# Sharing the score-stage token statistics between the Scalar and Vector engines, with a fourth input buffer

A Trainium2 kernel in raw Bass, reviewed for correctness before it was run.

## The reference

~~~python
import numpy as np
import jax
import jax.numpy as jnp
def _softmax(x, axis=-1):
    return jax.nn.softmax(x, axis=axis)
def _gelu(x):
    return jax.nn.gelu(x, approximate=True)
def _silu(x):
    return jax.nn.silu(x)
def _sigmoid(x):
    return jax.nn.sigmoid(x)
def _layernorm(x, axis=-1, eps=1e-05):
    m = jnp.mean(x, axis=axis, keepdims=True)
    v = jnp.var(x, axis=axis, keepdims=True)
    return (x - m) / jnp.sqrt(v + eps)
def _scatter_add(tgt, idx, src, axis=0):
    return tgt.at[idx].add(src)
def _segment_sum(src, seg, n):
    return jax.ops.segment_sum(src, seg, n)
kernel_name = 'mk_audio_tower_d1_tok_audfeat768_r4_43c7cb'
def setup_inputs(seed: int=0):
    np.random.seed(seed)
    _w = jnp.asarray
    def _rec_inputs():
        import jax
        import jax.numpy as jnp
        _rk = jax.random.key(seed)
        x = -0.000183583 + 0.999963 * jax.random.normal(jax.random.fold_in(_rk, 1), (64, 256, 192), jnp.float32)
        return x
    x = _rec_inputs()
    def _L0_tok_setup():
        import jax, jax.numpy as jnp
        import numpy as np
        KEEP_RATIO = 0.7
        LN_EPS = 1e-05
        key = jax.random.key(seed)
        k1, k2 = jax.random.split(key)
        B, N, D = (16, 2048, 192)
        x = jax.random.normal(k1, (B, N, D), dtype=jnp.float32)
        gamma = jnp.ones((D,), dtype=jnp.float32)
        beta = jnp.zeros((D,), dtype=jnp.float32)
        w = jax.random.normal(k2, (D,), dtype=jnp.float32) * (1.0 / np.sqrt(D))
        b = jnp.zeros((1,), dtype=jnp.float32)
        return {'x': x, 'gamma': gamma, 'beta': beta, 'w': w, 'b': b}
    _L0_tok_all = _L0_tok_setup()
    _L0_tok_in = {k: v for k, v in _L0_tok_all.items() if k in ('gamma', 'beta', 'w', 'b')}
    del _L0_tok_all
    def _L0_attn_setup():
        import jax, jax.numpy as jnp
        import numpy as np
        NH, DK, DV, D = (8, 64, 64, 192)
        DECAY = 0.95
        WRITE_STRENGTH = 0.1
        key = jax.random.key(seed)
        ks = jax.random.split(key, 6)
        s = 0.02
        return {'x': jax.random.normal(ks[0], (4, 1024, D), dtype=jnp.float32), 'w_key': jax.random.normal(ks[1], (NH * DK, D), dtype=jnp.float32) * s, 'w_value': jax.random.normal(ks[2], (NH * DV, D), dtype=jnp.float32) * s, 'w_query': jax.random.normal(ks[3], (NH * DK, D), dtype=jnp.float32) * s, 'w_gate': jax.random.normal(ks[4], (NH, D), dtype=jnp.float32) * s, 'w_out': jax.random.normal(ks[5], (D, NH * DV), dtype=jnp.float32) * s}
    _L0_attn_all = _L0_attn_setup()
    _L0_attn_in = {k: v for k, v in _L0_attn_all.items() if k in ('w_key', 'w_value', 'w_query', 'w_gate', 'w_out')}
    del _L0_attn_all
    def _L0_ffn_setup():
        import jax, jax.numpy as jnp
        import numpy as np
        DIM = 192
        HID = 128
        E = 16
        G = 8
        TOPK_G = 4
        TOPK_E = 4
        SCALE = 2.5
        B, S = (2, 512)
        key = jax.random.key(seed)
        ks = jax.random.split(key, 9)
        init = lambda k, shape: jax.random.normal(k, shape, dtype=jnp.float32) * 0.02
        z = lambda shape: jnp.zeros(shape, jnp.float32)
        return {'x': jax.random.normal(ks[0], (B, S, DIM), dtype=jnp.float32), 'gate_w': init(ks[1], (DIM, E)), 'gate_b': z((E,)), 'bias': z((E,)), 'Wu': init(ks[2], (E, DIM, HID)), 'bu': z((E, HID)), 'Wg': init(ks[3], (E, DIM, HID)), 'bg': z((E, HID)), 'Wd': init(ks[4], (E, HID, DIM)), 'bd': z((E, DIM)), 'sWu': init(ks[5], (DIM, HID)), 'sbu': z((HID,)), 'sWg': init(ks[6], (DIM, HID)), 'sbg': z((HID,)), 'sWd': init(ks[7], (HID, DIM)), 'sbd': z((DIM,))}
    _L0_ffn_all = _L0_ffn_setup()
    _L0_ffn_in = {k: v for k, v in _L0_ffn_all.items() if k in ('gate_w', 'gate_b', 'bias', 'Wu', 'bu', 'Wg', 'bg', 'Wd', 'bd', 'sWu', 'sbu', 'sWg', 'sbg', 'sWd', 'sbd')}
    del _L0_ffn_all
    return {'x': x, 'L0_tok_gamma': _L0_tok_in['gamma'], 'L0_tok_beta': _L0_tok_in['beta'], 'L0_tok_w': _L0_tok_in['w'], 'L0_tok_b': _L0_tok_in['b'], 'L0_attn_w_key': _L0_attn_in['w_key'], 'L0_attn_w_value': _L0_attn_in['w_value'], 'L0_attn_w_query': _L0_attn_in['w_query'], 'L0_attn_w_gate': _L0_attn_in['w_gate'], 'L0_attn_w_out': _L0_attn_in['w_out'], 'L0_ffn_gate_w': _L0_ffn_in['gate_w'], 'L0_ffn_gate_b': _L0_ffn_in['gate_b'], 'L0_ffn_bias': _L0_ffn_in['bias'], 'L0_ffn_Wu': _L0_ffn_in['Wu'], 'L0_ffn_bu': _L0_ffn_in['bu'], 'L0_ffn_Wg': _L0_ffn_in['Wg'], 'L0_ffn_bg': _L0_ffn_in['bg'], 'L0_ffn_Wd': _L0_ffn_in['Wd'], 'L0_ffn_bd': _L0_ffn_in['bd'], 'L0_ffn_sWu': _L0_ffn_in['sWu'], 'L0_ffn_sbu': _L0_ffn_in['sbu'], 'L0_ffn_sWg': _L0_ffn_in['sWg'], 'L0_ffn_sbg': _L0_ffn_in['sbg'], 'L0_ffn_sWd': _L0_ffn_in['sWd'], 'L0_ffn_sbd': _L0_ffn_in['sbd']}
def reference(x, L0_tok_gamma, L0_tok_beta, L0_tok_w, L0_tok_b, L0_attn_w_key, L0_attn_w_value, L0_attn_w_query, L0_attn_w_gate, L0_attn_w_out, L0_ffn_gate_w, L0_ffn_gate_b, L0_ffn_bias, L0_ffn_Wu, L0_ffn_bu, L0_ffn_Wg, L0_ffn_bg, L0_ffn_Wd, L0_ffn_bd, L0_ffn_sWu, L0_ffn_sbu, L0_ffn_sWg, L0_ffn_sbg, L0_ffn_sWd, L0_ffn_sbd):
    import jax
    import jax.numpy as jnp
    def _L0_tok_ref(x, gamma, beta, w, b):
        import jax, jax.numpy as jnp
        import numpy as np
        KEEP_RATIO = 0.7
        LN_EPS = 1e-05
        B, N, D = x.shape
        mu = jnp.mean(x, axis=-1, keepdims=True)
        var = jnp.mean(jnp.square(x - mu), axis=-1, keepdims=True)
        xn = (x - mu) * jax.lax.rsqrt(var + LN_EPS) * gamma + beta
        scores = jnp.einsum('bnd,d->bn', xn, w) + b[0]
        k = int(N * KEEP_RATIO)
        _, idx = jax.lax.top_k(scores, k)
        x_kept = jnp.take_along_axis(x, idx[..., None], axis=1)
        return x_kept
    def _L0_attn_ref(x, w_key, w_value, w_query, w_gate, w_out):
        import jax, jax.numpy as jnp
        import numpy as np
        NH, DK, DV, D = (8, 64, 64, 192)
        DECAY = 0.95
        WRITE_STRENGTH = 0.1
        B, S, _ = x.shape
        k = (x @ w_key.T).reshape(B, S, NH, DK)
        v = (x @ w_value.T).reshape(B, S, NH, DV)
        q = (x @ w_query.T).reshape(B, S, NH, DK)
        gate = jax.nn.sigmoid(x @ w_gate.T)
        k0 = k[0]
        v0 = v[0]
        g0 = gate[0]
        def step(fw, inp):
            q_t, k0_t, v0_t, g0_t = inp
            retrieved = jnp.einsum('bhk,hkv->bhv', q_t, fw)
            write = (WRITE_STRENGTH * g0_t)[:, None, None] * (k0_t[:, :, None] * v0_t[:, None, :])
            fw_new = DECAY * fw + jax.lax.stop_gradient(write)
            return (fw_new, retrieved)
        fw0 = jnp.zeros((NH, DK, DV), dtype=x.dtype)
        inputs = (q.transpose(1, 0, 2, 3), k0, v0, g0)
        _, retrieved = jax.lax.scan(step, fw0, inputs)
        retrieved = retrieved.transpose(1, 0, 2, 3).reshape(B, S, NH * DV)
        return x + retrieved @ w_out.T
    def _L0_ffn_ref(x, gate_w, gate_b, bias, Wu, bu, Wg, bg, Wd, bd, sWu, sbu, sWg, sbg, sWd, sbd):
        import jax, jax.numpy as jnp
        import numpy as np
        DIM = 192
        HID = 128
        E = 16
        G = 8
        TOPK_G = 4
        TOPK_E = 4
        SCALE = 2.5
        B, S = (2, 512)
        orig_shape = x.shape
        xt = x.reshape(-1, DIM)
        T = xt.shape[0]
        scores = jax.nn.softmax(xt @ gate_w + gate_b, axis=-1)
        orig_scores = jax.lax.stop_gradient(scores)
        s = scores + bias[None, :]
        s3 = s.reshape(T, G, E // G)
        group_scores = jax.lax.top_k(s3, 2)[0].sum(-1)
        gidx = jax.lax.top_k(group_scores, TOPK_G)[1]
        gmask = jnp.any(jnp.arange(G)[None, None, :] == gidx[:, :, None], axis=1)
        s_masked = jnp.where(gmask[:, :, None], s3, -jnp.inf).reshape(T, E)
        _, idx = jax.lax.top_k(s_masked, TOPK_E)
        w = jnp.take_along_axis(orig_scores, idx, axis=1) * SCALE
        w_full = jnp.zeros((T, E), xt.dtype).at[jnp.arange(T)[:, None], idx].add(w)
        up = jax.nn.silu(jnp.einsum('td,edh->teh', xt, Wu) + bu)
        gt = jnp.einsum('td,edh->teh', xt, Wg) + bg
        act = up * gt * w_full[:, :, None]
        y = jnp.einsum('teh,ehd->td', act, Wd) + w_full @ bd
        sh = jax.nn.silu(xt @ sWu + sbu) * (xt @ sWg + sbg)
        y = y + sh @ sWd + sbd
        return y.reshape(orig_shape)
    h = _L0_tok_ref(x, L0_tok_gamma, L0_tok_beta, L0_tok_w, L0_tok_b)
    h = h + _L0_attn_ref(_layernorm(h, axis=-1), L0_attn_w_key, L0_attn_w_value, L0_attn_w_query, L0_attn_w_gate, L0_attn_w_out)
    h = h + _L0_ffn_ref(_layernorm(h, axis=-1), L0_ffn_gate_w, L0_ffn_gate_b, L0_ffn_bias, L0_ffn_Wu, L0_ffn_bu, L0_ffn_Wg, L0_ffn_bg, L0_ffn_Wd, L0_ffn_bd, L0_ffn_sWu, L0_ffn_sbu, L0_ffn_sWg, L0_ffn_sbg, L0_ffn_sWd, L0_ffn_sbd)
    return h
_drawn_inputs = setup_inputs
def setup_inputs(seed=0):
    import zlib
    import numpy as np
    out = dict(_drawn_inputs(seed))
    spreads = {'L0_tok_gamma': (1.0, 0.2),
     'L0_tok_beta': (0.0, 0.1),
     'L0_ffn_gate_b': (0.0, 0.8),
     'L0_ffn_bias': (0.0, 0.371),
     'L0_ffn_bu': (0.0, 0.8),
     'L0_ffn_bg': (0.0, 0.8),
     'L0_ffn_bd': (0.0, 2.0),
     'L0_ffn_sbu': (0.0, 0.8),
     'L0_ffn_sbg': (0.0, 0.8),
     'L0_ffn_sbd': (0.0, 2.0)}
    factors = {'L0_attn_w_key': 7.778,
     'L0_attn_w_value': 7.169,
     'L0_attn_w_query': 7.139,
     'L0_attn_w_gate': 8.0,
     'L0_attn_w_out': 7.12,
     'L0_ffn_gate_w': 6.096,
     'L0_ffn_Wu': 8.0,
     'L0_ffn_Wg': 8.0,
     'L0_ffn_Wd': 8.0,
     'L0_ffn_sWu': 8.0,
     'L0_ffn_sWg': 8.0,
     'L0_ffn_sWd': 8.0}
    for name, (base, spread) in spreads.items():
        noise = np.random.default_rng([zlib.crc32(name.encode()), seed]).standard_normal(out[name].shape)
        drawn = base * np.exp(spread * noise) if base else spread * noise
        out[name] = jnp.asarray(drawn.astype(out[name].dtype))
    for name, factor in factors.items():
        out[name] = (out[name] * factor).astype(out[name].dtype)
    return out
~~~

## The kernel before

This version passed the check below.

Parts that the change does not touch are left out, as marked.

~~~python
from contextlib import ExitStack
import concourse.bass as bass
from concourse import mybir
B, N, D = 64, 256, 192
KEEP = int(N * 0.7)
STEPS = KEEP + KEEP % 2
TILES = STEPS // 2
TPC = 5
CHUNKS = TILES // TPC
CS = 2 * TPC
NH, DK = 8, 64
E, G, HID = 16, 8, 128
TOP = 4
SCALE = 2.5
EPS = 1e-5
DECAY, WRITE = 0.95, 0.1
HD = D // 2
R = CS * NH
CT = TPC * 128
HT = CT // 2
ROUNDS = (STEPS + 7) // 8
XC = 8
XCHUNKS = 128 // XC
XBUF = 3
GROUPS = ((0, 64), (64, 96), (96, 112), (112, 128))
S0 = STEPS // 2
TOK = TILES * 128
BLK = 256
BT2 = BLK // 128
ROOM = TOK + BLK
BLOCKS = (TOK * TOP - E) // BLK + E
BLOCKS += -BLOCKS % 4
ROWLEN = D + E + 1
AHEAD = 4
WAW = 2 * 2 * HID
def tower(nc, a, out):
    f32, u32, i32, bf16 = mybir.dt.float32, mybir.dt.uint32, mybir.dt.int32, mybir.dt.bfloat16
    ALU, ACT, AX = mybir.AluOpType, mybir.ActivationFunctionType, mybir.AxisListType
    es = ExitStack()
    with es:
        sb = lambda name, shape, dt=f32: es.enter_context(nc.sbuf_tensor(name, shape, dt))
        pb = lambda name, p, n: es.enter_context(nc.psum_tensor(name, [p, n], f32))
        sem = lambda name: es.enter_context(nc.semaphore(name))
# ... lines 44 to 67 left out
        rb = sb("rb", [128, E])
        iota = sb("iota", [128, E])
        causal = sb("causal", [R, CS])
        tdecay = sb("tdecay", [128, TPC])
        kv = sb("kv", [128, 4 * STEPS * NH])
        AT = kv[0:HD, 0:2 * STEPS * NH].rearrange("p (c n) -> p c n", c=2)
        BT = kv[0:HD, 2 * STEPS * NH:4 * STEPS * NH].rearrange("p (c n) -> p c n", c=2)
        W = sb("W", [HD, 2, D])
        taken = [0]
        def in_kv(p, n):
            lo = taken[0]
            taken[0] += n
            assert taken[0] <= 4 * STEPS * NH
            return kv[0:p, lo:lo + n]
        mhalf = sb("mhalf", [128, 128])
        xin = h[:, 0:XBUF * XC * D].rearrange("p (i n) -> p i n", i=XBUF)
        xst = h[:, TILES * D - 128 * 6:TILES * D].rearrange("p (n k) -> p n k", k=6)
        xmean = in_kv(128, 128)
        xscr = in_kv(128, D)
        xdot = in_kv(128, 128)
        xtmp = in_kv(128, 128)
        xvar = in_kv(128, 128)
        xrs = in_kv(128, 128)
        gam = in_kv(128, D)
        bet = in_kv(128, D)
        tw = in_kv(128, D)
        gamw = in_kv(128, D)
        tb = sb("tb", [128, 1])
        tcon = sb("tcon", [128, 1])
        tcon2 = sb("tcon2", [128, 1])
        sc = in_kv(B, 2 * N).rearrange("p (k n) -> p k n", k=2)
        top = [sb(f"top{u}", [B, 8]) for u in range(2)]
        idx = sb("idx", [B, ROUNDS * 8], u32)
        rowbase = sb("rowbase", [B, 1])
        rowi = sb("rowi", [B, ROUNDS * 8], u32)
        odd = sb("odd", [B, TILES], u32)
        gidx = sb("gidx", [128, TILES + 2 * TPC], u32)
        kidx = sb("kidx", [S0, 2], u32)
        kone = sb("kone", [S0, 2, 1], u32)
        used = [XBUF * XC * D]
        def in_h(p, x, y):
            lo = used[0]
            used[0] += x * y
            assert used[0] <= TILES * D - 128 * 6
            return h[0:p, lo:lo + x * y].rearrange("p (x y) -> p x y", x=x)
        wk, wq, wv, woT = (in_h(128, 4, D) for _ in range(4))
        wgt = sb("wgt", [HD, 2, NH])
        wgtb = in_h(HD, 2, NH * HD).rearrange("p c (k d) -> p c k d", k=NH)
        Gm, Hm = (in_h(HD, 2, NH * D).rearrange("p c (k d) -> p c k d", k=NH) for _ in range(2))
        x0 = in_h(S0, 2, D)
        x0st = sb("x0st", [S0, 2, 6])
        x0mv = sb("x0mv", [S0, 2, 2])
        x0r = sb("x0r", [S0, 2])
        x0n = in_h(S0, 2, D)
        x0T = sb("x0T", [HD, 2, STEPS])
# ... lines 123 to 136 left out
        P = sb("P", [R, CT])
# ... lines 138 to 173 left out
        xb = [in_kv(128, BT2 * ROWLEN).rearrange("p (t n) -> p t n", t=BT2) for u in range(4)]
        wac = [in_kv(HD, WAW) for u in range(2)]
        wdc = [in_kv(HID, D) for u in range(2)]
        xT = [in_kv(HD, 2 * BLK).rearrange("p (k n) -> p k n", k=2) for u in range(2)]
        sub = [in_kv(HID, BLK) for u in range(2)]
        acb = [in_kv(HID, BLK) for u in range(2)]
        yb = [rows[u % 2][:, :, :].rearrange("p j n -> p (j n)")[:, (u // 2) * BT2 * D:(u // 2 + 1) * BT2 * D]
              .rearrange("p (t n) -> p t n", t=BT2) for u in range(4)]
        wcur = [sb(f"wcur{u}", [128, BT2]) for u in range(4)]
        dest = [sb(f"dest{u}", [128, BT2]) for u in range(4)]
        dcur = [sb(f"dcur{u}", [128, BT2], u32) for u in range(4)]
        bcur = [sb(f"bcur{u}", [128, 2]) for u in range(4)]
        YW = 2 * TPC * D
        yin = [wall[:, u * YW:(u + 1) * YW].rearrange("p (q j n) -> p q j n", q=2, j=TPC) for u in range(2)]
        fin = hin
        X = [pb("X0", 128, 512), pb("X1", 128, 512)]
        O = [pb("O0", 128, 512), pb("O1", 128, 512)]
        U = [pb("U0", 128, 512), pb("U1", 128, 512)]
        V = [pb("V0", 128, 512), pb("V1", 128, 512)]
        score_d = nc.dram_tensor("score_d", [128, 128], f32, kind="Internal").ap()
        lists = nc.dram_tensor("lists", [E * ROOM + BLK + 4 * 128, ROWLEN], f32, kind="Internal").ap()
        yk = [nc.dram_tensor(f"yk{q}", [TOK + BLK, D], f32, kind="Internal").ap() for q in range(2)]
        row0_d = nc.dram_tensor("row0_d", [1, STEPS], u32, kind="Internal").ap()
        names = """firsts weights x_loaded0 x_loaded1 x_loaded2 x_used""".split()
        names += """stats_done mean_half mean_ready gamw_ready tcon_ready fold_ready var_ready rstd_ready mhalf_ready
            score_ready score_out score_in top8 top8i top8r rowi_ready odd_ready odd_moved""".split()
        names += """row0_out kidx_in kone_ready x0_in x0_stats x0_mv x0_rstd0 x0_rstd x0_norm x0_tp x0_copied
            wgtb_ready gh_mm gh_copied at_mm at_copied gate_mm gate_ready bt_scaled""".split()
        names += "fills pad_ready pads table tables_set zero_ready zeroed".split()
        names += "gath0 gath1 scat0 scat1 xl0 xl1 xl2 xl3 ysc0 ysc1 ysc2 ysc3 yl0 yl1 st0 st1".split()
        names += "fin_done0 fin_done1 pair_done0 pair_done1 tail_mult".split()
        per_chunk = dict(
            gcur_done=1, st_a=1, st_b=1, mv_a=1, mv_b=1, sd_a=1, sd_b=1, rs_a=1, rs_b=1, shift_a=1, shift_b=1,
            xn_a=1, xn_b=1, tp_a=TPC, tp_b=TPC, xT_a=TPC, xT_b=TPC, hx_done=1,
            abT_done=1, ab_tp=1, ab_done=1, s_mm=2, P_done=2, o_mm=3, h1_done=2, w_mm=1, W_done=1,
            lgT_mm=2, lgT_done=2, lg_tp=1, mx_done=1, sub_done=1, ex_done=1, sum_done=1, inv_done=1, prob_done=1,
            sel_done=1, gs_done=1, g8_done=1, gi_done=1, ghit_done=1, gm_done=1, pen_done=1, msk_done=1, e8_done=1,
            ei_done=1, ehit_done=1, picked_done=1, wf_done=1,
            pos_mm=1, row_done=1, carry_done=1, prod_done=1, slots_done=1,
            wT_tp=1, wT_done=1, up_mm=2, su_done=2, ac_done=2, y_mm=3, h_done=1)
        per_block = dict(b_tp=1, b_xT=1, b_wa=1, b_wd=1, b_cur=1, b_up=1, b_su=1, b_ac=1, b_down=1, b_y=1)
        names += list(per_chunk) + list(per_block)
        s = {n: sem(n) for n in names}
        def reach(name, m, k=None):
            per = {**per_chunk, **per_block}[name]
            return per * (m + AHEAD) + (per if k is None else k)
        def wait(eng, name, m, k=None):
            eng.wait_ge(s[name], reach(name, m, k))
        def wait_reg(eng, name, m, k=None):
            wait_alone(eng, s[name], reach(name, m, k))
        def wait_alone(eng, what, count):
            register = eng.to_reg(count)
            eng.wait_ge(s["weights"], NLOAD)
            eng.wait_ge(what, register)
        def pipeline(eng, first, second, third):
# ... lines 229 to 245 left out
        def resident(c):
            return h[:, bass.ds(c * (TPC * D), TPC * D)].rearrange("p (j d) -> p j d", d=D)
        ATT, SHA = (O[0], O[1], X[0]), (V[0], V[1], O[1])
        def tile_out(banks, j):
            return banks[j // 2][:, (j % 2) * D:(j % 2 + 1) * D]
        def _bc(ap, pos, n):
            shape = list(ap.shape)
            u = ap.unsqueeze(pos)
            shape.insert(pos, n)
            return u.to_broadcast(shape)
        loads = []
        SCAT = 16 * TPC * TOP
        CREDIT = SCAT // 2
        YSC = 16 * BT2
        block = es.enter_context(nc.Block())
        @block.sync
        def _(sp):
            def load(dst, src):
                sp.dma_start(dst, src).then_inc(s["weights"], 16)
                loads.append(1)
            def xload(i):
                sp.dma_start(xin[:, i % XBUF, :], a["x"].rearrange("b (u n) d -> (b u) (n d)", u=2)
                             [:, i * XC * D:(i + 1) * XC * D]).then_inc(s[f"x_loaded{i % XBUF}"], 16)
            row = lambda v, p: v.rearrange("(a n) -> a n", a=1).to_broadcast([p, v.shape[0]])
            for dst, src in ((gam, a["L0_tok_gamma"]), (tw, a["L0_tok_w"]), (bet, a["L0_tok_beta"]), (tb, a["L0_tok_b"])):
                sp.dma_start(dst[:, :], row(src, 128)).then_inc(s["firsts"], 16)
            for i in range(XBUF):
                xload(i)
            wav = wa.rearrange("p (e m c n) -> p m c e n", e=E, m=2, c=2)
            weights = [
                (ident[:, :], a["c_ident"]),
                (rowbase[:, :], a["c_rowbase"]),
                (wk[:, :, :], a["L0_attn_w_key"].rearrange("(c p) d -> p c d", p=128)),
                (wq[:, :, :], a["L0_attn_w_query"].rearrange("(c p) d -> p c d", p=128)),
                (wv[:, :, :], a["L0_attn_w_value"].rearrange("(c p) d -> p c d", p=128)),
                (woT[:, :, :], a["L0_attn_w_out"].rearrange("(c p) d -> p c d", p=128)),
                (wgt[:, :, :], a["L0_attn_w_gate"].rearrange("(c p) k -> p c k", p=HD)),
# ... lines 283 to 309 left out
            for i in range(XBUF, XCHUNKS):
                sp.wait_ge(s["x_used"], i - XBUF + 1)
                xload(i)
                for dst, src in weights[(i - XBUF) * share:(i - XBUF + 1) * share]:
# ... lines 314 to 358 left out
            def store(c, u, last=False):
                for half in range(2):
# ... lines 361 to 364 left out
                    else:
                        dst = outp[:, bass.ds(c * (CS * D), CS * D)].rearrange("b (j w d) -> b j w d", w=2, d=D)[:, :, half, :] \
                            if not last else out[:, c * CS:c * CS + CS - 1:2, :]
                        sp.dma_start(dst, src).then_inc(s[f"st{u}"], 16)
            load_y(0, 0)
# ... lines 370 to 373 left out
                    load_y(2 * it + u, u)
                    store(2 * it - 2 + u, u)
            for u in range(2):
                sp.wait_ge(s[f"fin_done{u}"], CHUNKS // 2)
                store(CHUNKS - 2 + u, u, last=(u == 1))
            for u in range(2):
                sp.wait_ge(s[f"st{u}"], 32 * (CHUNKS // 2))
        NLOAD = 16 * len(loads)
        @block.gpsimd
        def _(pool):
            for name, per in {**per_chunk, **per_block}.items():
                pool.sem_inc(s[name], AHEAD * per)
            nc.gpsimd.memset(mhalf[:, :], -0.5).then_inc(s["mhalf_ready"], 1)
            pool.wait_ge(s["mhalf_ready"], 1)
            for g, (lo, hi) in enumerate(GROUPS):
                pool.wait_ge(s["var_ready"], g + 1)
                nc.gpsimd.tensor_tensor(xrs[:, lo:hi], xvar[:, lo:hi], mhalf[:, lo:hi], ALU.pow)\
                    .then_inc(s["rstd_ready"], 1)
            pool.wait_ge(s["weights"], NLOAD)
            xrows = a["x"].rearrange("b n d -> (b n) d")
            pool.wait_ge(s["kone_ready"], 1)
            for i in range(2):
                pool.indirect_dma_start(out=x0[:, i, :], out_offset=None, in_=xrows,
                                        in_offset=bass.IndirectOffsetOnAxis(ap=kone[:, i, :], axis=0))\
                                            .then_inc(s["x0_in"], 16)
            pool.wait_ge(s["x0_mv"], 1)
            nc.gpsimd.tensor_scalar(x0r[:, :], x0mv[:, :, 1], EPS, None, ALU.add).then_inc(s["x0_rstd0"], 1)
            pool.wait_ge(s["x0_rstd0"], 1)
            nc.gpsimd.tensor_tensor(x0r[:, :], x0r[:, :], mhalf[0:S0, 0:2], ALU.pow).then_inc(s["x0_rstd"], 1)
            def gather(u):
                for j in range(TPC):
                    pool.indirect_dma_start(out=hin[u][:, j, :], out_offset=None, in_=xrows,
                                            in_offset=bass.IndirectOffsetOnAxis(ap=gcur[u][:, j:j + 1], axis=0))\
                                                .then_inc(s[f"gath{u}"], 16)
            pool.wait_ge(s["pad_ready"], 2)
            for u in range(2):
                pool.dma_start(lists[E * ROOM + 128 * u:E * ROOM + 128 * u + 128, :], pad[:, u, :])\
                    .then_inc(s[f"scat{u}"], CREDIT)
            for r in range(4):
                lo = E * ROOM + BLK + 128 * r
                pool.dma_start(lists[lo:lo + 128, :], pad[:, 0, :]).then_inc(s[f"ysc{r}"], YSC)
            def scatter(c, u):
                wait_reg(pool, "xn_b", c)
                wait_reg(pool, "slots_done", c)
                for k in range(TOP):
                    for j in range(TPC):
                        pool.indirect_dma_start(out=lists, out_offset=bass.IndirectOffsetOnAxis(ap=slots[u][:, j, k:k + 1], axis=0),
                                                in_=rows[u][:, j, :], in_offset=None).then_inc(s[f"scat{u}"], 16)
            for c in range(3):
                wait(pool, "gcur_done", c)
                if c == 2:
                    wait(pool, "hx_done", 0)
                gather(c % 2)
            with pool.Fori(0, CHUNKS // 2 - 1) as i:
                for u in range(2):
                    c = 2 * i + u
                    wait_reg(pool, "hx_done", c + 1)
                    wait_reg(pool, "gcur_done", c + 3)
                    gather(1 - u)
                    scatter(c, u)
            for u in range(2):
                scatter(CHUNKS - 2 + u, u)
            pool.wait_ge(s["zeroed"], 16 * 2 * (CHUNKS + 1))
            with pool.Fori(0, BLOCKS // 4) as i:
                for r in range(4):
                    wait_reg(pool, "b_y", 4 * i + r)
                    wait_alone(pool, s[f"ysc{(r + 2) % 4}"], YSC * (i + (2 if r >= 2 else 1)))
                    for t in range(BT2):
                        pool.indirect_dma_start(out=yk[r % 2], out_offset=bass.IndirectOffsetOnAxis(ap=dcur[r][:, t:t + 1], axis=0),
                                                in_=yb[r][:, t, :], in_offset=None, compute_op=ALU.add)\
                                                    .then_inc(s[f"ysc{r}"], 16)
        @block.vector
        def _(dve):
            v = nc.vector
            dve.wait_ge(s["firsts"], 64)
            v.tensor_tensor(gamw[:, :], gam[:, :], tw[:, :], ALU.mult).then_inc(s["gamw_ready"], 1)
            v.scalar_tensor_tensor(out=xscr[:, :], in0=bet[:, :], scalar=1.0, in1=tw[:, :], op0=ALU.mult, op1=ALU.mult,
                                   accum_out=tcon[:, :]).then_inc(s["tcon_ready"], 1)
            v.memset(pad[:, :, 0:D + E], 0.0).then_inc(s["pad_ready"], 1)
            v.memset(zero[:, :], 0.0).then_inc(s["zero_ready"], 1)
            v.memset(W[:, :, :], 0.0).then_inc(s["fills"], 1)
            v.memset(picked[:, :], 0.0).then_inc(s["fills"], 1)
            v.memset(wT[:, :], 1.0).then_inc(s["fills"], 1)
            v.memset(ones[:, :], 1.0).then_inc(s["fills"], 1)
            v.memset(one1[:, :], 1.0).then_inc(s["fills"], 1)
            v.memset(epsc[:, :], EPS).then_inc(s["fills"], 1)
            v.memset(gidx[:, TILES:], 0).then_inc(s["fills"], 1)
            dve.wait_ge(s["tcon_ready"], 1)
            v.tensor_tensor(tcon2[:, :], tcon[:, :], tb[:, :], ALU.add).then_inc(s["tcon_ready"], 1)
            dve.wait_ge(s["gamw_ready"], 1)
            def fold(g, r):
                v.tensor_tensor(xtmp[:, r], xst[:, r, 1], xst[:, r, 4], ALU.subtract).then_inc(s["fold_ready"], 1)
                v.tensor_tensor(xvar[:, r], xst[:, r, 2], xst[:, r, 5], ALU.add).then_inc(s["fold_ready"], 1)
                dve.wait_ge(s["fold_ready"], 4 * g + 2)
                v.tensor_tensor(xtmp[:, r], xtmp[:, r], xtmp[:, r], ALU.mult).then_inc(s["fold_ready"], 1)
                v.tensor_scalar(xvar[:, r], xvar[:, r], 1.0 / D, EPS, ALU.mult, ALU.add).then_inc(s["fold_ready"], 1)
                dve.wait_ge(s["fold_ready"], 4 * g + 4)
                v.scalar_tensor_tensor(out=xvar[:, r], in0=xtmp[:, r], scalar=0.25, in1=xvar[:, r], op0=ALU.mult, op1=ALU.add)\
                    .then_inc(s["var_ready"], 1)
            for i in range(XCHUNKS):
                dve.wait_ge(s[f"x_loaded{i % XBUF}"], 16 * (i // XBUF + 1))
                for k in range(XC):
                    xt = xin[:, i % XBUF, k * D:(k + 1) * D]
                    last = v.bn_stats(xst[:, i * XC + k, :], xt)
                last.then_inc(s["stats_done"], 1)
                r = slice(i * XC, (i + 1) * XC)
                dve.wait_ge(s["stats_done"], i + 1)
                v.tensor_tensor(xtmp[:, r], xst[:, r, 1], xst[:, r, 4], ALU.add).then_inc(s["mean_half"], 1)
                dve.wait_ge(s["mean_half"], i + 1)
                v.tensor_scalar(xmean[:, r], xtmp[:, r], 0.5, None, ALU.mult).then_inc(s["mean_ready"], 1)
                dve.wait_ge(s["mean_ready"], i + 1)
                for k in range(XC):
                    xt = xin[:, i % XBUF, k * D:(k + 1) * D]
                    n = i * XC + k
                    last = v.scalar_tensor_tensor(out=xt, in0=xt, scalar=xmean[:, n:n + 1], in1=gamw[:, :],
                                                  op0=ALU.subtract, op1=ALU.mult, accum_out=xdot[:, n:n + 1])
                last.then_inc(s["x_used"], 1)
                for g, (lo, hi) in enumerate(GROUPS):
                    if hi == (i + 1) * XC:
                        fold(g, slice(lo, hi))
            dve.wait_ge(s["rstd_ready"], len(GROUPS))
            dve.wait_ge(s["var_ready"], len(GROUPS))
            folds = 4 * len(GROUPS)
            v.tensor_tensor(xtmp[:, :], xrs[:, :], xrs[:, :], ALU.mult).then_inc(s["fold_ready"], 1)
            dve.wait_ge(s["fold_ready"], folds + 1)
            v.tensor_tensor(xtmp[:, :], xtmp[:, :], xvar[:, :], ALU.mult).then_inc(s["fold_ready"], 1)
            dve.wait_ge(s["fold_ready"], folds + 2)
            v.tensor_scalar(xtmp[:, :], xtmp[:, :], -0.5, 1.5, ALU.mult, ALU.add).then_inc(s["fold_ready"], 1)
            dve.wait_ge(s["x_used"], XCHUNKS)
            v.tensor_tensor(xdot[:, :], xdot[:, :], xrs[:, :], ALU.mult).then_inc(s["fold_ready"], 1)
            dve.wait_ge(s["fold_ready"], folds + 4)
            v.tensor_tensor(xdot[:, :], xdot[:, :], xtmp[:, :], ALU.mult).then_inc(s["fold_ready"], 1)
            dve.wait_ge(s["fold_ready"], folds + 5)
            dve.wait_ge(s["tcon_ready"], 2)
            v.tensor_scalar(xdot[:, :], xdot[:, :], tcon2[:, :], None, ALU.add).then_inc(s["score_ready"], 1)
            dve.wait_ge(s["weights"], NLOAD)
            v.tensor_copy(carry[:, :], base[:, :]).then_inc(s["fills"], 1)
            v.tensor_copy(pad[:, :, D + E], spare[:, :]).then_inc(s["pad_ready"], 1)
# ... lines 512 to 525 left out
            dve.wait_ge(s["top8i"], ROUNDS)
            v.tensor_scalar(rowi[:, :], idx[:, :], rowbase[:, :], None, ALU.add).then_inc(s["rowi_ready"], 1)
            dve.wait_ge(s["rowi_ready"], 1)
            v.tensor_copy(gidx[0:64, 0:TILES], rowi[:, 0:STEPS:2])
# ... lines 530 to 545 left out
            for hh in range(NH):
                dve.wait_ge(s["gate_ready"], hh + 1)
                v.tensor_tensor(gate[:, :], gate[:, :], wdec[:, :], ALU.mult).then_inc(s["bt_scaled"], 1)
                dve.wait_ge(s["bt_scaled"], 3 * hh + 1)
                dve.wait_ge(s["at_mm"], 4 * hh + 4)
                for c in range(2):
                    dst = BT[:, c, :].rearrange("p (s k) -> p s k", k=NH)[:, :, hh]
                    v.tensor_tensor(dst, (V[c])[0:HD, 0:STEPS], gate[:, :], ALU.mult).then_inc(s["bt_scaled"], 1)
            def norm(hc, n, c):
                for j in range(TPC):
# ... lines 556 to 561 left out
                wait(dve, "sd_" + n, c)
                wait(dve, "hx_done" if n == "a" else "xn_b", c - 1)
                v.reciprocal(rs[n][:, :], sd[n][:, :]).then_inc(s["rs_" + n], 1)
                wait(dve, "rs_" + n, c)
# ... lines 566 to 573 left out
            def mask(c):
                for k in range(2):
# ... lines 576 to 578 left out
                    v.tensor_tensor(dst, U[k][0:R, 0:HT].rearrange("p (t b) -> p t b", b=64),
                                    _bc(causal[:, k * TPC:(k + 1) * TPC], 2, 64), ALU.mult).then_inc(s["P_done"], 1)
            def attend(c, tiles):
                wait(dve, "hx_done", c)
# ... lines 583 to 588 left out
            def advance(c):
# ... lines 590 to 593 left out
                v.scalar_tensor_tensor(out=Wf, in0=Wf, scalar=DECAY ** CS, in1=O[1][0:HD, 0:2 * D],
                                       op0=ALU.mult, op1=ALU.add).then_inc(s["W_done"], 1)
            pk = picked[:, 0:TPC * E].rearrange("p (j e) -> p j e", e=E)
            def choose(i, u, meanwhile):
# ... lines 598 to 601 left out
                wait(dve, "mx_done", c)
                v.tensor_tensor(lg[:, :, :], logits, _bc(mx[:, :], 2, E), ALU.subtract).then_inc(s["sub_done"], 1)
                meanwhile()
                wait(dve, "ex_done", c)
# ... lines 606 to 633 left out
                wait(dve, "gm_done", c)
                v.tensor_scalar(gm[:, :, :], gm[:, :, :], -1.0, 1.0e30, ALU.add, ALU.mult).then_inc(s["pen_done"], 1)
                wait(dve, "pen_done", c)
                for w in range(2):
# ... lines 638 to 655 left out
            def place(i, u):
# ... lines 657 to 659 left out
                v.scalar_tensor_tensor(out=rows[u][:, :, D:D + E], in0=pk, scalar=SCALE,
                                       in1=prob[:, :, :], op0=ALU.mult, op1=ALU.mult).then_inc(s["wf_done"], 1)
                flat = prod[:, :, :].rearrange("p j (e k) -> p (j e) k", k=TOP)
                hflat = hit[:, :, :].rearrange("p j (e k) -> p (j e) k", k=TOP)
# ... lines 664 to 678 left out
            def shared_product(c):
                for k in range(2):
                    wait(dve, "su_done", c, k + 1)
                    v.scalar_tensor_tensor(out=ac[:, k, :], in0=V[k][:, 0:HT], scalar=bg[:, E:E + 1], in1=su[:, k, :],
                                           op0=ALU.add, op1=ALU.mult).then_inc(s["ac_done"], 1)
            def shared_out(c):
                hc = resident(c)
# ... lines 686 to 754 left out
            def product(i, r):
# ... lines 756 to 759 left out
                v.scalar_tensor_tensor(out=acb[r % 2][:, :], in0=U[r % 2][:, BLK:2 * BLK], scalar=bcur[r][:, 1:2],
                                       in1=sub[r % 2][:, :], op0=ALU.add, op1=ALU.mult).then_inc(s["b_ac"], 1)
            def scaled(i, r):
                b = 4 * i + r
# ... lines 764 to 766 left out
                for t in range(BT2):
                    last = v.tensor_scalar(yb[r][:, t, :], O[r % 2][:, t * D:(t + 1) * D], wcur[r][:, t:t + 1], None, ALU.mult)
                last.then_inc(s["b_y"], 1)
            pipeline(dve, prepare, product, scaled)
# ... lines 771 to 773 left out
                dve.wait_ge(s[f"yl{u}"], 32 * it)
                v.tensor_tensor(fin[u][:, :, :], yin[u][:, 0, :, :], h[:, bass.ds(c * (TPC * D), TPC * D)].rearrange("p (j d) -> p j d", d=D),
                                ALU.add).then_inc(s[f"pair_done{u}"], 1)
                dve.wait_ge(s[f"pair_done{u}"], it)
                v.tensor_tensor(fin[u][:, :, :], fin[u][:, :, :], yin[u][:, 1, :, :], ALU.add)\
                    .then_inc(s[f"fin_done{u}"], 1)
            dve.wait_ge(s["gath0"], 16 * TPC * (CHUNKS // 2 + 1))
            for u in range(2):
                finish(u, u, 1, True)
            with dve.Fori(2, CHUNKS // 2 + 1) as it:
                for u in range(2):
                    finish(2 * it - 2 + u, u, it, False)
        @block.scalar
        def _(act):
            ac_ = nc.scalar
            act.wait_ge(s["weights"], NLOAD)
            for m, dst in enumerate((Gm, Hm)):
                for hh in range(NH):
                    n = m * NH + hh
                    act.wait_ge(s["gh_mm"], n + 1)
                    ac_.activation(dst[:, :, hh, :], O[n % 2][0:HD, 0:2 * D].rearrange("p (c d) -> p c d", c=2), ACT.Copy)\
                        .then_inc(s["gh_copied"], 1)
            for c in range(2):
                last = ac_.activation(wgtb[:, c, :, :], _bc(wgt[:, c, :], 2, HD), ACT.Copy)
            last.then_inc(s["wgtb_ready"], 1)
            act.wait_ge(s["odd_moved"], 16)
            act.wait_ge(s["kone_ready"], 1)
            for u in range(2):
                ac_.activation(gcur[u][:, :], gidx[:, u * TPC:(u + 1) * TPC], ACT.Copy).then_inc(s["gcur_done"], 1)
            for i in range(2):
                act.wait_ge(s["x0_tp"], i + 1)
                ac_.activation(x0T[:, :, i:STEPS:2], X[i][0:HD, 0:256].rearrange("p (c t) -> p c t", c=2)[:, :, 0:S0], ACT.Copy)\
                    .then_inc(s["x0_copied"], 1)
            for hh in range(NH):
                act.wait_ge(s["gate_mm"], hh + 1)
                if hh:
                    act.wait_ge(s["bt_scaled"], 3 * hh)
                ac_.activation(gate[:, :], O[0][0:HD, 0:STEPS], ACT.Sigmoid).then_inc(s["gate_ready"], 1)
                for c in range(2):
                    act.wait_ge(s["at_mm"], 4 * hh + c + 1)
                    dst = AT[:, c, :].rearrange("p (s k) -> p s k", k=NH)[:, :, hh]
                    ac_.activation(dst, U[c][0:HD, 0:STEPS], ACT.Copy).then_inc(s["at_copied"], 1)
            act.wait_ge(s["bt_scaled"], 3 * NH)
            act.wait_ge(s["at_copied"], 2 * NH)
            def spread(n, c):
                wait(act, "mv_" + n, c)
                ac_.activation(sd[n][:, :], mv[n][:, :, 1], ACT.Sqrt, bias=epsc[:, :]).then_inc(s["sd_" + n], 1)
            def apply(dst, src, scale, n):
                for j in range(TPC):
                    last = ac_.activation(dst[:, j, 0:D], src[:, j, :], ACT.Identity, scale=scale[:, j:j + 1], bias=shift[n][:, j:j + 1])
# ... lines 824 to 832 left out
            def experts_rows(i, u):
                c = 2 * i + u
                scaled, scattered = act.to_reg(reach("shift_b", c)), act.to_reg(SCAT * i + CREDIT)
                act.wait_ge(s["weights"], NLOAD)
                act.wait_ge(s["shift_b"], scaled)
                act.wait_ge(s[f"scat{u}"], scattered)
                apply(rows[u], resident(c), rs["b"], "b").then_inc(s["xn_b"], 1)
            def evac_T(n, c, beside=lambda j: None):
                for j in range(TPC):
                    wait(act, "tp_" + n, c, j + 1)
                    ac_.activation(xnT[n][:, :, j * 128:(j + 1) * 128], X[j % 2][0:HD, 0:256].rearrange("p (c t) -> p c t", c=2),
                                   ACT.Copy).then_inc(s["xT_" + n], 1)
                    beside(j)
            def keys_in(c):
                wait(act, "ab_tp", c - 1)
                wait(act, "s_mm", c - 1)
                ac_.activation(ATc[:, :, :], AT[:, :, bass.ds(c * R, R)], ACT.Copy)
                ac_.activation(BTc[:, :, :], BT[:, :, bass.ds(c * R, R)], ACT.Copy).then_inc(s["abT_done"], 1)
            def indices(i, u):
                act.wait_ge(s[f"gath{u}"], 16 * TPC * i)
                ac_.activation(gcur[u][:, :], gidx[:, bass.ds((2 * i + u) * TPC, TPC)], ACT.Copy)\
                    .then_inc(s["gcur_done"], 1)
            def keys_out(c):
                wait(act, "ab_tp", c)
                wait(act, "w_mm", c - 1)
                ac_.activation(Ac[:, :], O[0][0:R, 0:D], ACT.Copy, scale=DECAY ** CS)
                ac_.activation(Bc[:, :], O[0][0:R, D:2 * D], ACT.Copy).then_inc(s["ab_done"], 1)
            def logits_out(c):
                for k in range(2):
# ... lines 862 to 865 left out
            def softmax(c):
                wait(act, "sub_done", c)
                ac_.activation(ex[:, :, :], lg[:, :, :], ACT.Exp).then_inc(s["ex_done"], 1)
            def shared(c, k):
                wait(act, "up_mm", c, k + 1)
                wait(act, "ac_done", c - 1)
                ac_.activation(su[:, k, :], U[k][:, 0:HT], ACT.Silu, bias=bu[:, E:E + 1]).then_inc(s["su_done"], 1)
            def weights_out(c):
                wait(act, "wT_tp", c)
                wait(act, "y_mm", c - 1)
                ac_.activation(wT[0:E, 0:384], X[0][0:E, 0:384], ACT.Copy)
                ac_.activation(wT[0:E, 384:CT], X[1][0:E, 0:CT - 384], ACT.Copy).then_inc(s["wT_done"], 1)
            def turn(i, u, enters=True, attends=True):
                c = 2 * i + u
# ... lines 880 to 923 left out
            def prepare(i, r):
# ... lines 925 to 931 left out
                wait(act, "b_down", b - 2)
                ac_.activation(wdc[r % 2][:, :], wd[:, bass.ds(e * D, D)], ACT.Copy).then_inc(s["b_wd"], 1)
            def silu(i, r):
                b = 4 * i + r
# ... lines 936 to 942 left out
        def _(pe):
            mm = nc.tensor.matmul
            pe.wait_ge(s["weights"], NLOAD)
            for m, (left, right) in enumerate(((wk, wq), (wv, woT))):
                for hh in range(NH):
# ... lines 948 to 982 left out
            def keys(c):
# ... lines 984 to 988 left out
                last.then_inc(s["ab_tp"], 1)
            def transposes(src, n, c, beside=lambda j: None):
                wait(pe, "xn_" + n, c)
                for j in range(TPC):
# ... lines 993 to 1001 left out
            def scores(c):
                wait(pe, "su_done", c - 2)
                for g in range(2):
                    wait(pe, "xT_a", c, 3 if g == 0 else TPC)
                    for k in range(2):
                        last = mm(U[g][0:R, 0:HT], ATc[:, k, :], xnT["a"][:, k, g * HT:(g + 1) * HT], start=(k == 0), stop=(k == 1))
                    last.then_inc(s["s_mm"], 1)
            def outputs(c, tiles):
                wait(pe, "ab_done", c)
                wait(pe, "W_done", c - 1)
                for j in tiles:
                    if j == 2:
                        wait(pe, "h_done", c - 2)
                    wait(pe, "P_done", c, 1 if 128 * (j + 1) <= HT else 2)
                    t = slice(j * 128, (j + 1) * 128)
                    for k in range(2):
# ... lines 1018 to 1037 left out
            def shared(c, attends):
                wait(pe, "ac_done", c - 1)
                wait(pe, "h_done", c - 1)
                wait(pe, "P_done", c + 1 if attends else c)
                wait(pe, "carry_done", c - 1)
                shared_half(c, 0)
# ... lines 1044 to 1052 left out
            def places(c):
# ... lines 1054 to 1059 left out
                last.then_inc(s["pos_mm"], 1)
            def weights(c, u, enters):
                wait(pe, "wf_done", c)
                if enters:
# ... lines 1064 to 1147 left out
_INS = ['x', 'L0_tok_gamma', 'L0_tok_beta', 'L0_tok_w', 'L0_tok_b', 'L0_attn_w_key', 'L0_attn_w_value', 'L0_attn_w_query',
        'L0_attn_w_gate', 'L0_attn_w_out', 'L0_ffn_gate_w', 'L0_ffn_gate_b', 'L0_ffn_bias', 'L0_ffn_Wu', 'L0_ffn_bu', 'L0_ffn_Wg',
        'L0_ffn_bg', 'L0_ffn_Wd', 'L0_ffn_bd', 'L0_ffn_sWu', 'L0_ffn_sbu', 'L0_ffn_sWg', 'L0_ffn_sbg', 'L0_ffn_sWd', 'L0_ffn_sbd']
_TURNED = ('L0_attn_w_gate', 'L0_attn_w_out', 'L0_ffn_bu', 'L0_ffn_bg')
def shape_constants():
# ... lines 1153 to 1157 left out
    return {
        "c_ident": np.eye(128, dtype=f),
        "c_rowbase": (np.arange(B) * N).astype(f)[:, None],
        "c_wdec": np.tile((WRITE * DECAY ** (-(t % CS + 1.0))).astype(f), (HD, 1)),
# ... lines 1162 to 1165 left out
        "c_base": np.tile(np.arange(E, dtype=f) * ROOM, (128, 1)),
        "c_blki": np.arange(BLOCKS, dtype=f)[None, :],
        "c_earlier": np.triu(np.ones((128, 128), f), 1),
        "c_iota": np.tile(np.arange(E, dtype=f), (128, 1)),
    }
def kernel(**inputs):
# ... lines 1172 to 1178 left out
    for name, v in given.items():
        arrays[f"in_{name}"] = v
        aps[name] = nc.dram_tensor(f"in_{name}", v.shape, mybir.dt.from_np(v.dtype), kind="ExternalInput").ap()
    out = nc.dram_tensor("out_0", (B, KEEP, D), mybir.dt.float32, kind="ExternalOutput").ap()
# ... lines 1183 to 1185 left out
~~~

## The change

The opening pass over `x`, which computes a layer-norm mean and variance and a weighted dot product for every token, ran its statistics on the Vector engine alone. This version gives the first `XA = 5` tokens of each eight-token chunk to the Scalar engine. A scaled Copy with an accumulator output gives the mean, and a Square biased by that mean gives the sum of squared deviations. The Vector engine keeps `bn_stats` for the other three tokens, starts the next chunk's statistics early to cover its own latencies, and still does every dot product. A fourth input buffer, carved from `kv`, lets the loads run further ahead.

~~~diff
--- before.py
+++ after.py
@@ -20,9 +20,10 @@
 HT = CT // 2
 ROUNDS = (STEPS + 7) // 8
 XC = 8
 XCHUNKS = 128 // XC
-XBUF = 3
+XBUF = 4
+XA = 5
 GROUPS = ((0, 64), (64, 96), (96, 112), (112, 128))
 S0 = STEPS // 2
 TOK = TILES * 128
 BLK = 256
@@ -79,12 +80,13 @@
             taken[0] += n
             assert taken[0] <= 4 * STEPS * NH
             return kv[0:p, lo:lo + n]
         mhalf = sb("mhalf", [128, 128])
-        xin = h[:, 0:XBUF * XC * D].rearrange("p (i n) -> p i n", i=XBUF)
+        xin = [h[:, i * XC * D:(i + 1) * XC * D] for i in range(XBUF - 1)] + [in_kv(128, XC * D)]
         xst = h[:, TILES * D - 128 * 6:TILES * D].rearrange("p (n k) -> p n k", k=6)
         xmean = in_kv(128, 128)
         xscr = in_kv(128, D)
+        xpass = in_kv(128, D)
         xdot = in_kv(128, 128)
         xtmp = in_kv(128, 128)
         xvar = in_kv(128, 128)
         xrs = in_kv(128, 128)
@@ -103,9 +105,9 @@
         odd = sb("odd", [B, TILES], u32)
         gidx = sb("gidx", [128, TILES + 2 * TPC], u32)
         kidx = sb("kidx", [S0, 2], u32)
         kone = sb("kone", [S0, 2, 1], u32)
-        used = [XBUF * XC * D]
+        used = [(XBUF - 1) * XC * D]
         def in_h(p, x, y):
             lo = used[0]
             used[0] += x * y
             assert used[0] <= TILES * D - 128 * 6
@@ -193,10 +195,10 @@
         score_d = nc.dram_tensor("score_d", [128, 128], f32, kind="Internal").ap()
         lists = nc.dram_tensor("lists", [E * ROOM + BLK + 4 * 128, ROWLEN], f32, kind="Internal").ap()
         yk = [nc.dram_tensor(f"yk{q}", [TOK + BLK, D], f32, kind="Internal").ap() for q in range(2)]
         row0_d = nc.dram_tensor("row0_d", [1, STEPS], u32, kind="Internal").ap()
-        names = """firsts weights x_loaded0 x_loaded1 x_loaded2 x_used""".split()
-        names += """stats_done mean_half mean_ready gamw_ready tcon_ready fold_ready var_ready rstd_ready mhalf_ready
+        names = """firsts weights x_loaded0 x_loaded1 x_loaded2 x_loaded3 x_used""".split()
+        names += """act_mean act_var stats_done mean_half mean_ready gamw_ready tcon_ready fold_ready var_ready rstd_ready mhalf_ready
             score_ready score_out score_in top8 top8i top8r rowi_ready odd_ready odd_moved""".split()
         names += """row0_out kidx_in kone_ready x0_in x0_stats x0_mv x0_rstd0 x0_rstd x0_norm x0_tp x0_copied
             wgtb_ready gh_mm gh_copied at_mm at_copied gate_mm gate_ready bt_scaled""".split()
         names += "fills pad_ready pads table tables_set zero_ready zeroed".split()
@@ -263,9 +265,9 @@
             def load(dst, src):
                 sp.dma_start(dst, src).then_inc(s["weights"], 16)
                 loads.append(1)
             def xload(i):
-                sp.dma_start(xin[:, i % XBUF, :], a["x"].rearrange("b (u n) d -> (b u) (n d)", u=2)
+                sp.dma_start(xin[i % XBUF][:, :], a["x"].rearrange("b (u n) d -> (b u) (n d)", u=2)
                              [:, i * XC * D:(i + 1) * XC * D]).then_inc(s[f"x_loaded{i % XBUF}"], 16)
             row = lambda v, p: v.rearrange("(a n) -> a n", a=1).to_broadcast([p, v.shape[0]])
             for dst, src in ((gam, a["L0_tok_gamma"]), (tw, a["L0_tok_w"]), (bet, a["L0_tok_beta"]), (tb, a["L0_tok_b"])):
                 sp.dma_start(dst[:, :], row(src, 128)).then_inc(s["firsts"], 16)
@@ -385,9 +387,9 @@
                 pool.sem_inc(s[name], AHEAD * per)
             nc.gpsimd.memset(mhalf[:, :], -0.5).then_inc(s["mhalf_ready"], 1)
             pool.wait_ge(s["mhalf_ready"], 1)
             for g, (lo, hi) in enumerate(GROUPS):
-                pool.wait_ge(s["var_ready"], g + 1)
+                pool.wait_ge(s["var_ready"], 2 * (g + 1))
                 nc.gpsimd.tensor_tensor(xrs[:, lo:hi], xvar[:, lo:hi], mhalf[:, lo:hi], ALU.pow)\
                     .then_inc(s["rstd_ready"], 1)
             pool.wait_ge(s["weights"], NLOAD)
             xrows = a["x"].rearrange("b n d -> (b n) d")
@@ -460,40 +462,57 @@
             v.memset(gidx[:, TILES:], 0).then_inc(s["fills"], 1)
             dve.wait_ge(s["tcon_ready"], 1)
             v.tensor_tensor(tcon2[:, :], tcon[:, :], tb[:, :], ALU.add).then_inc(s["tcon_ready"], 1)
             dve.wait_ge(s["gamw_ready"], 1)
+            def own(t, r, q=None):
+                t = t[:, r] if q is None else t[:, r, q]
+                return t.rearrange("p (i k) -> p i k", k=XC)[:, :, XA:]
             def fold(g, r):
-                v.tensor_tensor(xtmp[:, r], xst[:, r, 1], xst[:, r, 4], ALU.subtract).then_inc(s["fold_ready"], 1)
-                v.tensor_tensor(xvar[:, r], xst[:, r, 2], xst[:, r, 5], ALU.add).then_inc(s["fold_ready"], 1)
+                acts = xvar[:, r].rearrange("p (i k) -> p i k", k=XC)[:, :, 0:XA]
+                v.tensor_tensor(own(xtmp, r), own(xst, r, 1), own(xst, r, 4), ALU.subtract).then_inc(s["fold_ready"], 1)
+                v.tensor_tensor(own(xvar, r), own(xst, r, 2), own(xst, r, 5), ALU.add).then_inc(s["fold_ready"], 1)
+                v.tensor_scalar(acts, acts, 1.0 / D, EPS, ALU.mult, ALU.add).then_inc(s["var_ready"], 1)
                 dve.wait_ge(s["fold_ready"], 4 * g + 2)
-                v.tensor_tensor(xtmp[:, r], xtmp[:, r], xtmp[:, r], ALU.mult).then_inc(s["fold_ready"], 1)
-                v.tensor_scalar(xvar[:, r], xvar[:, r], 1.0 / D, EPS, ALU.mult, ALU.add).then_inc(s["fold_ready"], 1)
+                v.tensor_tensor(own(xtmp, r), own(xtmp, r), own(xtmp, r), ALU.mult).then_inc(s["fold_ready"], 1)
+                v.tensor_scalar(own(xvar, r), own(xvar, r), 1.0 / D, EPS, ALU.mult, ALU.add).then_inc(s["fold_ready"], 1)
                 dve.wait_ge(s["fold_ready"], 4 * g + 4)
-                v.scalar_tensor_tensor(out=xvar[:, r], in0=xtmp[:, r], scalar=0.25, in1=xvar[:, r], op0=ALU.mult, op1=ALU.add)\
-                    .then_inc(s["var_ready"], 1)
-            for i in range(XCHUNKS):
-                dve.wait_ge(s[f"x_loaded{i % XBUF}"], 16 * (i // XBUF + 1))
-                for k in range(XC):
-                    xt = xin[:, i % XBUF, k * D:(k + 1) * D]
-                    last = v.bn_stats(xst[:, i * XC + k, :], xt)
-                last.then_inc(s["stats_done"], 1)
-                r = slice(i * XC, (i + 1) * XC)
+                v.scalar_tensor_tensor(out=own(xvar, r), in0=own(xtmp, r), scalar=0.25, in1=own(xvar, r), op0=ALU.mult,
+                                       op1=ALU.add).then_inc(s["var_ready"], 1)
+            def stats(i, lo, hi):
+                for k in range(lo, hi):
+                    last = v.bn_stats(xst[:, i * XC + k, :], xin[i % XBUF][:, k * D:(k + 1) * D])
+                return last
+            def half(i):
+                r = slice(i * XC + XA, (i + 1) * XC)
                 dve.wait_ge(s["stats_done"], i + 1)
                 v.tensor_tensor(xtmp[:, r], xst[:, r, 1], xst[:, r, 4], ALU.add).then_inc(s["mean_half"], 1)
+            dve.wait_ge(s["x_loaded0"], 16)
+            stats(0, XA, XC).then_inc(s["stats_done"], 1)
+            half(0)
+            for i in range(XCHUNKS):
+                if i + 1 < XCHUNKS:
+                    dve.wait_ge(s[f"x_loaded{(i + 1) % XBUF}"], 16 * ((i + 1) // XBUF + 1))
+                    stats(i + 1, XA, XA + 1)
+                r = slice(i * XC + XA, (i + 1) * XC)
                 dve.wait_ge(s["mean_half"], i + 1)
                 v.tensor_scalar(xmean[:, r], xtmp[:, r], 0.5, None, ALU.mult).then_inc(s["mean_ready"], 1)
+                if i + 1 < XCHUNKS:
+                    stats(i + 1, XA + 1, XC).then_inc(s["stats_done"], 1)
                 dve.wait_ge(s["mean_ready"], i + 1)
+                dve.wait_ge(s["act_var"], i + 1)
                 for k in range(XC):
-                    xt = xin[:, i % XBUF, k * D:(k + 1) * D]
+                    xt = xin[i % XBUF][:, k * D:(k + 1) * D]
                     n = i * XC + k
                     last = v.scalar_tensor_tensor(out=xt, in0=xt, scalar=xmean[:, n:n + 1], in1=gamw[:, :],
                                                   op0=ALU.subtract, op1=ALU.mult, accum_out=xdot[:, n:n + 1])
                 last.then_inc(s["x_used"], 1)
+                if i + 1 < XCHUNKS:
+                    half(i + 1)
                 for g, (lo, hi) in enumerate(GROUPS):
                     if hi == (i + 1) * XC:
                         fold(g, slice(lo, hi))
             dve.wait_ge(s["rstd_ready"], len(GROUPS))
-            dve.wait_ge(s["var_ready"], len(GROUPS))
+            dve.wait_ge(s["var_ready"], 2 * len(GROUPS))
             folds = 4 * len(GROUPS)
             v.tensor_tensor(xtmp[:, :], xrs[:, :], xrs[:, :], ALU.mult).then_inc(s["fold_ready"], 1)
             dve.wait_ge(s["fold_ready"], folds + 1)
             v.tensor_tensor(xtmp[:, :], xtmp[:, :], xvar[:, :], ALU.mult).then_inc(s["fold_ready"], 1)
@@ -785,8 +804,21 @@
                     finish(2 * it - 2 + u, u, it, False)
         @block.scalar
         def _(act):
             ac_ = nc.scalar
+            for i in range(XCHUNKS):
+                act.wait_ge(s[f"x_loaded{i % XBUF}"], 16 * (i // XBUF + 1))
+                for k in range(XA):
+                    n = i * XC + k
+                    last = ac_.activation(xpass[:, :], xin[i % XBUF][:, k * D:(k + 1) * D], ACT.Copy, scale=1.0 / D,
+                                          accum_out=xmean[:, n:n + 1])
+                last.then_inc(s["act_mean"], 1)
+                act.wait_ge(s["act_mean"], i + 1)
+                for k in range(XA):
+                    n = i * XC + k
+                    last = ac_.activation(xpass[:, :], xin[i % XBUF][:, k * D:(k + 1) * D], ACT.Square, scale=-1.0,
+                                          bias=xmean[:, n:n + 1], accum_out=xvar[:, n:n + 1])
+                last.then_inc(s["act_var"], 1)
             act.wait_ge(s["weights"], NLOAD)
             for m, dst in enumerate((Gm, Hm)):
                 for hh in range(NH):
                     n = m * NH + hh
~~~

## The check

The check is the build for the chip, then a run in the instruction-level simulator with its race detector on. The run must end, and the outputs must be finite and agree with the reference within bounds. The ways it can end:

A. it passes
B. a data race: two accesses to the same memory (SBUF, PSUM or DRAM) that nothing orders, a PSUM bank conflict among them
C. a semaphore race: a wait that different increments can meet, or an increment or clear that is not ordered with a wait and can change what the wait sees
D. deadlock or hang: instructions wait on each other for ever, whether the build finds the cycle, the simulator stops, or the run times out
E. NaN or inf turns up in an output or on the way
F. wrong values: finite, but they differ from the reference by more than the check allows
G. a read of memory that was never written or still holds another tile's data, or an access out of bounds
H. the build refuses the kernel: no space, an operand or instruction that the hardware rules do not allow, or a check of the builder such as low-precision accumulation
I. the chip stops the program with an error

## The review, before the run

**Scratch `xpass`, the least trusted place.** Ten activations per chunk, 160 in all, write the whole of `xpass`. Nothing reads it. The only own-engine wait in the loop is `act.wait_ge(s["act_mean"], i + 1)`, so within each group of five the writes overlap with no semaphore between them. The engine is a strict FIFO (the Trainium skill, "PSUM — Partial Sum Buffer"), and the measured same-engine hazard is read-after-write (the Trainium skill, "VectorE: DVE Perf Modes"). Write-after-write into a dead buffer should therefore be harmless. A detector that demands an observed completion for every pair would still report it. The visible old code has no clear precedent, because its dot product writes in place.

**Input buffers.** Load `i` into `xin[i % 4]` waits for `x_used >= i - 3`, so chunk `i - 4` is finished. Its Vector readers end in `x_used`. Its Scalar readers are covered because the in-place dot product follows `dve.wait_ge(s["act_var"], i + 1)`. Each `x_loaded` semaphore has one load in flight. Safe.

**Progress.** The Vector engine at chunk `i` needs load `i + 1`, hence `x_used >= i - 2`, which is already reached. The Scalar engine waits only on loads and on itself. No cycle.

**`xmean` and `xvar`.** The Scalar engine writes columns `8i` to `8i+4`; the Vector engine writes `8i+5` to `8i+7` and, in `xvar`, `fold` also rescales the Scalar columns in place. Square reads its bias after the `act_mean` wait. The Vector engine reads the Scalar columns only after `act_var`. `fold` runs in the same trip, after that wait, so all its columns are present.

**Counts.**
- `stats_done` is 1 from the prologue and `i + 2` after trip `i`. `half(i)` waits for `i + 1`.
- `mean_half` and `mean_ready` advance once per chunk.
- `fold_ready` stays at four per group, so the tail offset `folds` holds.
- `var_ready` is now two per group. Pool waits for `2 * (g + 1)` and the tail for `2 * len(GROUPS)`. Only the Vector engine increments it, in order.

**Uninitialised reads.** `xst` is written only for the last three tokens of a chunk. `own(...)` and `half` read only those. The tail's full-width `xtmp` is overwritten from `xrs` first.

**Space and aliasing.** Visible prologue use of `kv` was 2112 columns. It becomes 2112 + 1536 + 192 = 3840 of 5760. The `in_h` base is still 3 * 1536 = 4608, so that layout does not move. `sc` moves from the `AT` half into the `BT` half, at 3328 to 3840. `AT` and `BT` are written only after the top-k chain through `kone_ready` and `x0_tp`, so the old contents are dead. The visible semaphore names come to about 145, below the 256 on the core, of which some are reserved.

**Shapes.** `own` and `acts` split a strided dimension into `[p, i, 3]` and `[p, i, 5]`. Every group bound is a multiple of 8. Copy with an immediate scale is already used in `keys_out`. Square takes a `[128, 1]` bias.

**Elided weight loads.** The slices now spread over 12 rounds instead of 13. This is safe if the hidden `share` derives from `XCHUNKS - XBUF`; a fixed number could drop loads.

**Numerics.** Copy sums `x / D` to the mean. Square sums `(mean - x)^2`, which `fold` scales by `1/D` and adds `EPS`. The `bn_stats` formula stays for the rest. Rounding differs by about 1e-7 in a score. With 64 rows of 256 scores of spread near 1, roughly 1e6 pairs exist per unit of gap, so about 0.1 new order swaps are expected. A swap would exchange two output rows. The risk is small but real.

Chances: A 56%, B 26%, C 1%, D 2%, E 2%, F 8%, G 2%, H 3%, I 0%.

Forecast: A.

## The result

The version failed with a data race.

~~~text
RaceCondition: Single-core race (core 0)
WRITE(kv) without proper synchronization with prior op WRITE(kv) which is Activation instruction #1, but this WRITE is only synchronized with Activation instructions through #0.
Prior Instruction I-2932 : ACT Activation wait:S[x_loaded0]>=16 out=[dt.float32@kv_set+1856:[[5760, 128], [1, 192]], dt.float32@kv_set+1536:[[5760, 128], [1, 1]]] in=[dt.float32@h_set:[[17280, 128], [1, 192]], 0, 0.005208333333333333, 0] func=ActivationFunctionType.Copy 
Current Instruction I-2933 : ACT Activation out=[dt.float32@kv_set+1856:[[5760, 128], [1, 192]], dt.float32@kv_set+1537:[[5760, 128], [1, 1]]] in=[dt.float32@h_set+192:[[17280, 128], [1, 192]], 0, 0.005208333333333333, 0] func=ActivationFunctionType.Copy 
~~~

## The repair

A later version passed the same check. Against the failing version:

~~~diff
--- before.py
+++ after.py
@@ -79,19 +79,19 @@
             lo = taken[0]
             taken[0] += n
             assert taken[0] <= 4 * STEPS * NH
             return kv[0:p, lo:lo + n]
         mhalf = sb("mhalf", [128, 128])
         xin = [h[:, i * XC * D:(i + 1) * XC * D] for i in range(XBUF - 1)] + [in_kv(128, XC * D)]
         xst = h[:, TILES * D - 128 * 6:TILES * D].rearrange("p (n k) -> p n k", k=6)
         xmean = in_kv(128, 128)
         xscr = in_kv(128, D)
-        xpass = in_kv(128, D)
+        xpass = [in_kv(128, XA * D) for _ in range(2)]
         xdot = in_kv(128, 128)
         xtmp = in_kv(128, 128)
         xvar = in_kv(128, 128)
         xrs = in_kv(128, 128)
         gam = in_kv(128, D)
         bet = in_kv(128, D)
         tw = in_kv(128, D)
         gamw = in_kv(128, D)
         tb = sb("tb", [128, 1])
@@ -803,25 +803,27 @@
                 for u in range(2):
                     finish(2 * it - 2 + u, u, it, False)
         @block.scalar
         def _(act):
             ac_ = nc.scalar
             for i in range(XCHUNKS):
                 act.wait_ge(s[f"x_loaded{i % XBUF}"], 16 * (i // XBUF + 1))
                 for k in range(XA):
                     n = i * XC + k
-                    last = ac_.activation(xpass[:, :], xin[i % XBUF][:, k * D:(k + 1) * D], ACT.Copy, scale=1.0 / D,
+                    last = ac_.activation(xpass[0][:, k * D:(k + 1) * D], xin[i % XBUF][:, k * D:(k + 1) * D], ACT.Copy, scale=1.0 / D,
                                           accum_out=xmean[:, n:n + 1])
                 last.then_inc(s["act_mean"], 1)
                 act.wait_ge(s["act_mean"], i + 1)
+                if i:
+                    act.wait_ge(s["act_var"], i)
                 for k in range(XA):
                     n = i * XC + k
-                    last = ac_.activation(xpass[:, :], xin[i % XBUF][:, k * D:(k + 1) * D], ACT.Square, scale=-1.0,
+                    last = ac_.activation(xpass[1][:, k * D:(k + 1) * D], xin[i % XBUF][:, k * D:(k + 1) * D], ACT.Square, scale=-1.0,
                                           bias=xmean[:, n:n + 1], accum_out=xvar[:, n:n + 1])
                 last.then_inc(s["act_var"], 1)
             act.wait_ge(s["weights"], NLOAD)
             for m, dst in enumerate((Gm, Hm)):
                 for hh in range(NH):
                     n = m * NH + hh
                     act.wait_ge(s["gh_mm"], n + 1)
                     ac_.activation(dst[:, :, hh, :], O[n % 2][0:HD, 0:2 * D].rearrange("p (c d) -> p c d", c=2), ACT.Copy)\
                         .then_inc(s["gh_copied"], 1)
~~~

## Which parts matter

Each of these was run through the same check:

- only the part of the repair at lines 812 to 812 (from `last = ac_.activation(xpass[:, :], xin[i % XBUF][:, k * D:(k + 1) * D]`) of the failing version: was refused by the build ("IndexError: too many indices for AP: access pattern is 1-dimensional, but 2 were indexed /   line 1215, in kernel: tower(nc, aps, out) /   line 805, in tower: @block.scalar")
- only the part of the repair at lines 816 to 818 (from `for k in range(XA):`) of the failing version: was refused by the build ("IndexError: too many indices for AP: access pattern is 1-dimensional, but 2 were indexed /   line 1217, in kernel: tower(nc, aps, out) /   line 805, in tower: @block.scalar")
- the repair without its part at lines 88 to 88 (from `xpass = in_kv(128, D)`) of the failing version: was refused by the build ("IndexError: too many indices for AP: access pattern is 1-dimensional, but 2 were indexed /   line 1217, in kernel: tower(nc, aps, out) /   line 805, in tower: @block.scalar")

## Why

**The fault.** The Scalar loop writes one scratch tile, `xpass = in_kv(128, D)`, from all ten activations of every trip. In each group of five, only the last instruction carries an increment, and no wait stands between the members:

`last = ac_.activation(xpass[:, :], xin[i % XBUF][:, k * D:(k + 1) * D], ACT.Copy, scale=1.0 / D,`

**Reading the message.** The addresses identify the tile. `in_kv` hands out 1536 columns for the fourth `xin` buffer, so `xmean` starts at 1536, `xscr` at 1664 and `xpass` at 1856.

I-2932 writes `kv_set+1856` and accumulator column 1536, and waits for `x_loaded0`. It is the Copy of trip `i = 0`, `k = 0`. I-2933 writes the same 192 columns at 1856 and accumulator column 1537, and reads `h_set+192`, so it is `k = 1` of the same trip.

The accumulator columns differ; the `xpass` ranges are identical. I-2933 has no wait, so nothing shows that the Activation instruction the detector numbers #1 has completed. The tool says the write "is only synchronized with Activation instructions through #0". Two overlapping writes by the Scalar engine therefore count as a race, even though they were issued in order.

The report stops at the first pair. By reading, two more kinds of pair lacked order: the five Squares among themselves, and the Squares of trip `i` against the Copies of trip `i + 1`. The `x_loaded` wait of the later trip does not cover the second kind, because its load needs at most `x_used >= i - 2`.

**What the repair does.** `xpass` becomes two tiles of `XA * D` columns, and each activation writes its own slice `k * D:(k + 1) * D`. This removes every overlap within a group, including the reported one. Copies and Squares now use different tiles.

Reuse across trips is ordered. Copies of trip `i + 1` follow `act.wait_ge(s["act_mean"], i + 1)`. Squares of a later trip follow the new `act.wait_ge(s["act_var"], i)`. The cost is 1728 more columns, so the visible prologue use goes from 3840 to 5568 of 5760.

This is a cure in the checker's terms, because the writes of one group no longer overlap and each reuse of a slice follows a wait. The numbers computed do not change, since no line reads `xpass`.

**What the runs of parts decide.** Nothing about the race. All three were refused by the build, because `xpass[0]` or `xpass[1]` on a plain tile gives a one-dimensional access pattern, which `[:, ...]` then indexes with two indices. They show only that neither changed call site builds without the new declaration.

**Not settled.** Whether the `act_var` wait is needed once there are two tiles was not run separately. In the passing version the Squares read five `xmean` columns after an increment on the fifth Copy alone, so the detector evidently lets one observed increment cover earlier instructions of that engine. By that rule the `act_mean` wait of trip `i` already covers the Squares of trip `i - 1`, and the new wait would be redundant (not run). A single tile with a wait before each write would also be ordered, at the price of a wait per activation (not run).

The fourth buffer, the `own` views, `fold`, and the doubled `var_ready` counts are unchanged in the version that passed.

## On a chip

Probably only the checker objects: no line reads `xpass`, the accumulators go to distinct columns, and "PSUM — Partial Sum Buffer" in the Trainium skill says the Scalar engine's queue is strict FIFO, so either landing order leaves the same results. This rests on the code and that page; no skill page measures unsynchronised write-after-write on the Scalar engine.

## The review in hindsight

The review named the cause. It put `xpass` first, counted the ten writes per trip, saw that `act_mean` was the only own-engine wait, and wrote that a "detector that demands an observed completion for every pair would still report it". It gave B 26% and still chose A.

The step that went wrong was the weight given to "Write-after-write into a dead buffer should therefore be harmless." That answers whether the values can go wrong. The check also runs a race detector, and the dead contents of the buffer do not make the two writes ordered.

The review then weighed the missing precedent as neutral: "The visible old code has no clear precedent". The same observation points the other way. In the printed Scalar and Vector loops that issue several writes before one `last.then_inc`, such as `bn_stats` into `xst[:, i * XC + k, :]` and `apply` into `dst[:, j, 0:D]`, each trip writes its own slice. Among those, the new loop was the only one to repeat a destination.

It also looked only "within each group of five". The pair of Squares in one trip and Copies in the next had no wait either.

## What to carry to other kernels

When an instruction is used only for its accumulator, check its main output as well: a throwaway tile written repeatedly by one engine with no wait between can be a write-after-write race to the detector, as it was here on the Scalar engine, even if nobody reads it. Give each instruction of an unwaited group its own slice, and check that the next reuse of that slice follows an explicit drain of the writing engine, or a wait on an increment attached to the earlier write itself or to a later compute instruction of the same in-order engine. Judge separately whether the values can go wrong and whether the checker sees an order; in-order issue on one engine bore only on the first here.
